# A change to a kernel

A Trainium2 kernel in raw Bass. Each change is traced through the code before it is run; then its result is given, and at the end why.

## The inputs

From the reference program:

~~~python
kernel_name = 'mk_prb_d1_jaxref_r4_4b6281'
~~~

The reference program's inputs, by name, type and shape:

~~~text
L0_attn_hidden_states: float32 [1, 2048, 512]
L0_attn_in_proj_w: float32 [2048, 512]
L0_attn_conv_w: float32 [1024, 4]
L0_attn_conv_b: float32 [1024]
L0_attn_x_proj_w: float32 [64, 1024]
L0_attn_dt_proj_w: float32 [1024, 32]
L0_attn_dt_proj_b: float32 [1024]
L0_attn_A: float32 [1024, 16]
L0_attn_D: float32 [1024]
L0_attn_out_proj_w: float32 [512, 1024]
L0_ffn_gate_w: float32 [64, 512]
L0_ffn_w_gate: float32 [64, 512, 352]
L0_ffn_w_up: float32 [64, 512, 352]
L0_ffn_w_down: float32 [64, 352, 512]
L0_ffn_sw_gate: float32 [512, 704]
L0_ffn_sw_up: float32 [512, 704]
L0_ffn_sw_down: float32 [704, 512]
~~~

## The kernel

This version passes the check below. Parts that the changes do not touch are left out, as marked.

~~~python
from contextlib import ExitStack
import concourse.bass as bass
from concourse import mybir
F32 = mybir.dt.float32
I32 = mybir.dt.int32
U32 = mybir.dt.uint32
F32R = mybir.dt.float32r
ALU = mybir.AluOpType
ACT = mybir.ActivationFunctionType
AX = mybir.AxisListType.X
P = 128
T, H = 2048, 512
KH = H // P
CH = 512
NCH = T // CH
TJ = CH // P
DI, NS, RANK, TAPS = 1024, 16, 32, 4
ND = DI // P
STEPS = NCH * ND
E, TOPK, CAP, I = 64, 6, 64, 352
# ... lines 21 to 25 left out
XS = H + E
ROWS = T + CAP
GS = 2
NG = NS // GS
EPS = 1e-5
HD = P // 2
NB = 4
DB = P // NB
# ... lines 34 to 42 stand in the diff
def stage1(nc, io, keep):
    with ExitStack() as ctx:
        def sb(name, shape, dt=F32):
            return ctx.enter_context(nc.sbuf_tensor(name, shape, dt))
        def ps(name, shape):
            return ctx.enter_context(nc.psum_tensor(name, shape, F32))
        def sem(name):
            return ctx.enter_context(nc.semaphore(name))
        ssm, ident, gidx, sidx = keep["ssm"], keep["ident"], keep["gidx"], keep["sidx"]
        x, win, tile_in = keep["diag"], keep["C"], keep["tile_in"]
        sel, sel4, BT, diag = keep["sel"], keep["sel4"], keep["BT"], keep["diag"]
        wp = [sb(f"w_in_parts_{n}", [P, 2, KH * P], F32R) for n in ("hi", "lo")]
        xp = [sb(f"xT_parts_{n}", [P, 2, KH, CH], F32R) for n in ("hi", "lo")]
        dtr0, dtx = keep["dtr0"], keep["dtx"]
# ... lines 57 to 86 left out
        zl0, r0 = (wu_flat[:, TOPK * TJ * E + n * CH:TOPK * TJ * E + (n + 1) * CH] for n in range(2))
# ... lines 88 to 98 left out
        sz = sb("silu_gate", [P, 2, CH])
        pT = ps("p_xT", [P, KH, CH])
# ... lines 101 to 122 left out
        s_dt0ps, s_z0, s_dt0, s_spread = sem("first_dt_in_psum"), sem("first_softplus_parts"), sem("first_dt_ready"), sem("first_dt_spread")
        s_lid, s_lps2, s_idx = sem("lists_ready"), sem("lists_in_psum"), sem("lists_stored")
        s_xTs, s_btps, s_bt = sem("xnT_stored"), sem("BT_in_psum"), sem("BT_ready")
# ... lines 126 to 131 left out
        bank = {tile: n % 2 for n, tile in enumerate(order)}
        XT_CUT = 5
# ... lines 134 to 137 left out
        def _(sp):
# ... lines 139 to 161 left out
            for c in range(NCH):
# ... lines 163 to 168 left out
                if c == NCH - 1:
# ... lines 170 to 175 left out
                    for b in range(NB):
                        for p in range(NB):
                            sp.dma_start(dtr0[DB * p:DB * p + DB, b, :], zl0[DB * b:DB * b + DB, :]).then_inc(s_spread, 16)
                for h in range(2):
# ... lines 180 to 185 left out
                    own = slice(0, XT_CUT) if h == 0 else slice(XT_CUT, ND)
                    sp.wait_ge(s_xt, ND * c + own.stop)
                    sp.dma_start(xt_v[c][:, own, :], xt[:, own, :]).then_inc(s_xts, 16)
                sp.wait_ge(s_ssm, c + 1)
                for h in range(2):
                    own = slice(c * CH + h * CH // 2, c * CH + (h + 1) * CH // 2)
                    sp.dma_start(io["ts_d"][c][:, h * CH // 2:(h + 1) * CH // 2], ssm[E * h:E * h + RANK, :]).then_inc(s_bcs, 16)
                    sp.dma_start(io["bc_d"][:, own], ssm[E * h + RANK:E * h + E, :]).then_inc(s_bcs, 16)
                if c == NCH - 1:
                    sp.wait_ge(s_val, NCH)
                    sp.wait_ge(s_spread, 16 * NB * NB)
                    sp.wait_ge(s_dt0, 2)
# ... lines 198 to 204 left out
                if c == NCH - 3:
                    sp.dma_start(keep["A"][:, :, :], io["A"]).then_inc(keep["s_par"], 16)
                    sp.dma_start(keep["D"][:, :], io["D"]).then_inc(keep["s_par"], 16)
                    sp.dma_start(keep["dt_b"][:, :], io["dt_b"]).then_inc(keep["s_par"], 16)
# ... lines 209 to 219 left out
        def _(pool):
            pool.memset(zero[:, :], 0.0).then_inc(s_z, 1)
            pool.memset(ident[:, :], 0.0).then_inc(s_ident, 1)
# ... lines 223 to 226 left out
            pool.iota(eioi[:, :, :], [[0, TJ], [1, E]], base=0, channel_multiplier=0).then_inc(s_const, 1)
            pool.iota(tioi[:, :], [[-P, NCH * TJ]], base=T, channel_multiplier=-1).then_inc(s_const, 1)
            pool.iota(sioi[:, :], [[1, CAP]], base=0, channel_multiplier=0).then_inc(s_const, 1)
            pool.memset(BT[:, NCH * BTC:], 0.0).then_inc(keep["s_sel"], 1)
# ... lines 231 to 235 left out
            def w_lo(c, n):
                half, d = order[n]
# ... lines 238 to 243 left out
            def first_diagonals(k):
                pool.wait_ge(s_bt, 1)
                pool.wait_ge(s_xn, 2 * TJ)
                pool.tensor_tensor(diag[:, k, :].rearrange("p (a r) -> p a r", a=ND), sel[:, :].unsqueeze(1).to_broadcast([P, ND, HD]),
                                   BT[:, k * ND:k * ND + ND].unsqueeze(2).to_broadcast([P, ND, HD]), ALU.mult).then_inc(keep["s_diag"], 1)
            def first_dt():
                pool.wait_ge(s_z0, 4)
# ... lines 251 to 259 stand in the diff
            pool.tensor_tensor(sel4[:, :], sel[:, 0:DB], sel[:, DB:HD], ALU.add).then_inc(keep["s_sel"], 1)
            for c in range(NCH):
                for n in range(2 * ND):
                    w_lo(c, n)
# ... lines 264 to 272 left out
            for a in range(2):
                pool.dma_start(io["moe"][a * ROWS + T:(a + 1) * ROWS, :], io["moe"][a * ROWS:a * ROWS + CAP, :]).then_inc(keep["s_sc"], 16)
                pool.wait_ge(keep["s_sc"], 16 * a + 16)
        @block.vector
        def _(dve):
# ... lines 278 to 289 left out
            def ln_stats(c):
# ... lines 291 to 297 left out
                dve.tensor_scalar(vare[:, :], mv[:, :, 1], EPS, None, ALU.add).then_inc(s_var, 1)
            def ln_norm(c):
# ... lines 300 to 302 left out
                for j in range(TJ):
                    dve.tensor_scalar(xs[:, j, 0:H], x[:, c * TJ + j, :],
                                      mv[:, j, 0:1], rstd[:, j:j + 1], ALU.subtract, ALU.mult).then_inc(s_xn, 1)
# ... lines 306 to 314 left out
            def softmax_shift(c):
# ... lines 316 to 318 left out
                dve.tensor_tensor(sh[:, :, :], lg, mx[:, :].unsqueeze(2).to_broadcast([P, TJ, E]), ALU.subtract).then_inc(s_sh, 1)
            def scores(c):
# ... lines 321 to 325 left out
                dve.tensor_tensor(xs[:, :, H:XS], ex[:, :, :], rs[:, :].unsqueeze(2).to_broadcast([P, TJ, E]), ALU.mult).then_inc(s_sc, 1)
# ... lines 327 to 399 left out
            dve.tensor_copy(lid2[:, CAP:2 * CAP], lidx[NP:E, :]).then_inc(s_lid, 1)
            dve.tensor_copy(lid2s[:, 0:CAP], lidx[0:NP, :]).then_inc(s_lid, 1)
            dve.tensor_scalar(lid2s[:, CAP:2 * CAP], lidx[NP:E, :], float(ROWS), None, ALU.add).then_inc(s_lid, 1)
# ... lines 403 to 409 left out
        def _(act):
            act.wait_ge(s_w, 64)
            def w_hi(c, n):
# ... lines 413 to 415 left out
                half, d = order[n]
# ... lines 417 to 419 left out
                act.activation(wp[0][:, n % 2, :], win[:, tile, :], ACT.Copy).then_inc(s_whi, 1)
            def take_xT(c):
# ... lines 422 to 424 left out
                act.activation(xnT[:, :, :], pT[:, :, :], ACT.Copy).then_inc(s_xnT, 1)
                act.activation(xp[0][:, c % 2, :, :], pT[:, :, :], ACT.Copy).then_inc(s_xhi, 1)
            def first_tap(c, d):
# ... lines 428 to 430 left out
                act.activation(xt[:, d, :], pIn[bank["x", d]][:, :], ACT.Identity, bias=cb[:, d:d + 1],
                               scale=cw[:, d, TAPS - 1:TAPS]).then_inc(s_acc, 1)
# ... lines 433 to 435 left out
            def silu_gate(c, d):
# ... lines 437 to 440 left out
                act.activation(sz[:, d % 2, :], pIn[bank["gate", d]][:, :], ACT.Silu).then_inc(s_sz, 1)
            def take_V(c):
                act.wait_ge(s_vps, c + 1)
                if c > 0:
# ... lines 445 to 451 stand in the diff
                act.wait_ge(s_dt0ps, 1)
                act.wait_ge(keep["s_par"], 48)
                b = keep["dt_b"][:, 0:1]
                act.activation(zl0, pT[:, 1, :], ACT.Abs, bias=b).then_inc(s_z0, 1)
                act.activation(r0, pT[:, 1, :], ACT.Relu, bias=b).then_inc(s_z0, 1)
                act.wait_ge(s_z0, 2)
                act.activation(zl0, zl0, ACT.Exp, scale=-1.0).then_inc(s_z0, 1)
                act.wait_ge(s_z0, 3)
                act.activation(zl0, zl0, ACT.Ln, bias=1.0).then_inc(s_z0, 1)
# ... lines 461 to 463 left out
            for c in range(NCH):
                act.wait_ge(s_conv, ND * c + ND)
                act.activation(xr[:, :, 0:TAPS - 1], xr[:, :, CH:CH + TAPS - 1], ACT.Copy).then_inc(s_halo, 1)
# ... lines 467 to 471 left out
                act.activation(lT[:, :], pL[:, 0:CH // 2], ACT.Copy).then_inc(s_lT, 1)
# ... lines 473 to 478 left out
                act.activation(ex[:, :, :], sh[:, :, :], ACT.Exp).then_inc(s_ex, 1)
# ... lines 480 to 508 left out
                act.activation(ssm[:, :], pL[:, 0:CH // 2], ACT.Copy).then_inc(s_ssm, 1)
# ... lines 510 to 513 left out
        def _(pe):
# ... lines 515 to 533 left out
            def in_proj(c, n):
                half, d = order[n]
# ... lines 536 to 540 left out
                for at, (p, q, k) in enumerate(parts):
                    ins = pe.matmul(pIn[n % 2][:, :], wp[p][:, n % 2, k * P:(k + 1) * P], xp[q][:, c % 2, k, :],
                                    start=at == 0, stop=at == len(parts) - 1)
                ins.then_inc(s_in if half == "x" else s_zps, 1)
            def turn_BC(c):
                pe.wait_ge(s_ssm, c + 1)
# ... lines 547 to 557 stand in the diff
                    pe.wait_ge(s_V, c)
                for j in range(TJ):
                    r = slice(E * (j // 2), E * (j // 2) + E)
                    ins = pe.transpose(lg[:, j, :], lT[r, (j % 2) * P:(j % 2 + 1) * P], ident[r, r])
# ... lines 562 to 564 left out
            def turn_ranks(c):
                pe.wait_ge(s_val, c + 1)
                for j in range(TJ):
                    ins = pe.transpose(pV[:, j * P:(j + 1) * P], val[:, j, :], ident[:, :])
# ... lines 569 to 571 left out
            for c in range(NCH):
# ... lines 573 to 591 left out
                if c == NCH - 2:
                    pe.wait_ge(tile_in.s_wdt, 32)
                    pe.wait_ge(s_xhi, NCH)
                    pe.matmul(pT[:, 1, :], tile_in.wdt[:, :], tile_in.ts[:, :], start=True, stop=True).then_inc(s_dt0ps, 1)
# ... lines 596 to 599 left out
            pe.transpose(pL_scatter, lid2s[:, :], ident[0:NP, 0:NP]).then_inc(s_lps2, 1)
def stages2and3(nc, io, keep):
    with ExitStack() as ctx:
        def sb(name, shape, dt=F32):
            return ctx.enter_context(nc.sbuf_tensor(name, shape, dt))
        def ps(name, shape):
            return ctx.enter_context(nc.psum_tensor(name, shape, F32))
        def sem(name):
            return ctx.enter_context(nc.semaphore(name))
        ident, sel, sel4, gidx, sidx = keep["ident"], keep["sel"], keep["sel4"], keep["gidx"], keep["sidx"]
        diag, Cb, A, Dp, dtb = keep["diag"], keep["C"], keep["A"], keep["D"], keep["dt_b"]
        tile_in, BT, load_C, load_xT = keep["tile_in"], keep["BT"], keep["load_C"], keep["load_xT"]
        wdt, ts, xa = tile_in.wdt, tile_in.ts, tile_in.xa
        s_par, s_xa, s_wdt, s_diag, s_C = keep["s_par"], tile_in.s_xa, tile_in.s_wdt, keep["s_diag"], keep["s_C"]
        wg, wu, s_wg, s_wu = tile_in.wg, tile_in.wu, tile_in.s_wg, tile_in.s_wu
        gb, yo, si = (keep[n] for n in ("gated", "expert_y", "scatter_rows"))
# ... lines 616 to 639 stand in the diff
        s_wd = sem("w_down_loaded")
        s_xg = sem("tokens_gathered")
        s_gi, s_si = sem("gather_rows_set"), sem("scatter_rows_set")
        s_dtps, s_za, s_zr, s_ze, s_zl, s_dt, s_dtc = (
            sem("dt_in_psum"), sem("dt_abs_ready"), sem("dt_relu_ready"), sem("dt_exp_ready"), sem("dt_ln_ready"),
            sem("dt_ready"), sem("dt_copied"))
        s_dtr = [sem(f"dt_block{b}_loaded") for b in range(NB)]
        s_dtx, s_dxTps, s_dxT = sem("dtx_ready"), sem("dtxT_in_psum"), [sem(f"dtxT_ready{h}") for h in range(2)]
        s_bps, s_dA, s_scan, s_hc, s_sum, s_cry = (sem("dBx_in_psum"), sem("dA_ready"), sem("scan_done"), sem("hc_ready"),
# ... lines 649 to 654 left out
        s_past = sem("wait_passed2")
        s_sz, s_xD, s_g, s_c0 = sem("silu_gate_loaded"), sem("x_times_D_ready"), sem("gated_ready"), sem("buffers_cleared")
        CLEARED = 7
        shared = [w[:, :, :, :].rearrange("p a k i -> p (a k i)").rearrange("p (k i) -> p k i", i=ISH) for w in (wg, wu)]
# ... lines 659 to 666 stand in the diff
        pGs, pUs = ([pB[:, b, n * CH:(n + 1) * CH] for b in range(2)] for n in range(2))
        pO = [pY, pG, pU, pM]
        rows = [min(P, ISH - m * P) for m in range(NI)]
        NK = ND + NI
        def at_rows(m):
            return slice(P - ITAIL, P) if m == NI - 1 else slice(0, P)
        tiles = [(gc[:, d, :], wo[:, d, :]) for d in range(ND)] + [(hs[at_rows(m), m, :], swd[at_rows(m), m, :]) for m in range(NI)]
        def w_parts(part, m, a):
            if m == NI - 1:
                return wparts[m % 2][:, 2 * part, :, ITAIL * a:ITAIL * a + ITAIL]
# ... lines 677 to 691 left out
        block = ctx.enter_context(nc.Block())
        @block.sync
        def _(sp):
            sp.sem_inc(s_gst, 32)
            sp.sem_inc(s_sz, 16)
            def load_wd(i):
                for m, (at, k) in enumerate(IK):
                    sp.dma_start(wd[0:k, :, m, :], io["w_down"][i][:, at:at + k, :].rearrange("a p h -> p a h")).then_inc(s_wd, 16)
            def spread_dt(n):
# ... lines 701 to 707 stand in the diff
            for i in range(STEPS):
                c, d = i // ND, i % ND
                sp.wait_ge(s_dtps, i + 2)
                if i + 2 < STEPS:
                    tile_in.load_dt(sp, i + 2)
# ... lines 713 to 715 left out
                if i + 1 < STEPS:
                    tile_in.load_gate(sp, i + 1)
                else:
                    sp.dma_start(wg[:, :, :, :].rearrange("p a k i -> p (a k i)"), io["sw_gate"]).then_inc(s_w3[0], 16)
                sp.wait_ge(s_hc, NG * ND * c + 5)
                if c + 1 < NCH:
                    load_C(sp, c + 1, d)
# ... lines 723 to 729 stand in the diff
                sp.dma_start(io["g_d"][i], gb[:, 1 - i % 2, :]).then_inc(s_gst, 16)
                sp.wait_ge(s_ups, i + 2)
                if i + 1 < STEPS:
                    tile_in.load_up(sp, i + 1)
# ... lines 734 to 736 left out
                if i + 2 < STEPS:
                    tile_in.load_xa(sp, i + 2)
# ... lines 739 to 742 left out
                if i + 1 == STEPS:
                    sp.dma_start(wo, io["w_out"]).then_inc(s_wo, 16)
            sp.wait_ge(s_hc, NG * STEPS + 4)
            sp.wait_ge(s_gst, 16 * (STEPS + 2))
            sp.dma_start(gc, g_v[0]).then_inc(s_gc, 16)
# ... lines 748 to 755 left out
            for b in range(NB):
                sp.wait_ge(s_dtr[b], 16 * NB * STEPS)
# ... lines 758 to 773 left out
            for c in range(1, NCH):
                sp.wait_ge(s_kused, NK * c + 2)
                sp.dma_start(gc, g_v[c]).then_inc(s_gc, 16)
# ... lines 777 to 781 left out
        def _(pool):
            def gather_rows(n, u):
                pool.tensor_copy(gi[:, u:u + 1], gidx[:, n:n + 1] if isinstance(n, int) else gidx[:, bass.ds(n, 1)]).then_inc(s_gi, 1)
            def gather(n, u):
                pool.wait_ge(s_gi, n + 1)
                pool.sem_inc(s_past, 1)
                pool.indirect_dma_start(xg[:, :], None, io["xn_d"],
                                        bass.IndirectOffsetOnAxis(ap=gi[:, u:u + 1].bitcast(U32), axis=0)).then_inc(s_xg, 16)
            def scatter_rows(n, u):
                pool.wait_ge(s_sc, 16 * n + 16)
                pool.tensor_copy(si[:, u:u + 1], sidx[:, n - 1:n] if isinstance(n, int) else sidx[:, bass.ds(n - 1, 1)]).then_inc(s_si, 1)
            def scatter(n, u):
# ... lines 794 to 797 left out
                pool.indirect_dma_start(io["moe"], bass.IndirectOffsetOnAxis(ap=si[:, u:u + 1].bitcast(U32), axis=0),
                                        yo[:, u, :], None, compute_op=ALU.add).then_inc(s_sc, 16)
# ... lines 800 to 804 left out
            with pool.Fori(0, NCH // 2) as cc:
                for cp in range(2):
                    c = 2 * cc + cp
                    with pool.Fori(0, ND // 2) as j:
                        for u in range(2):
                            i = ND * c + (2 * j + u)
                            pool.wait_ge(s_C, 32 * ND * c + 32 * ND)
                            for g in range(NG):
                                m, b, q = g // NB, g % NB, g % NBUF
                                if g == GATHER_AT:
                                    gather_rows(i + 1, 1 - u)
                                if g == SCATTER_AT:
                                    scatter_rows(i + 1, 1 - u)
# ... lines 818 to 824 stand in the diff
                                if g == SCATTER_AT:
                                    scatter(i, u)
            scatter(STEPS, 0)
# ... lines 828 to 830 left out
            with pool.Fori(0, NCH) as c:
                pool.wait_ge(s_xc, 48 * c + 48)
                pool.wait_ge(s_gu, NI * c + 1)
                for j in range(TJ):
                    pool.tensor_tensor(ma[:, j, :], ma[:, j, :], mb[:, j, :], ALU.add).then_inc(s_p1, 1)
                for j in range(TJ):
                    pool.wait_ge(s_p1, TJ * c + (j + 1))
                    own = xc[:, bass.ds(TJ * c + j, 1), :].rearrange("p a h -> p (a h)")
                    ins = pool.tensor_tensor(own, own, ma[:, j, :], ALU.add)
                ins.then_inc(s_base, 1)
# ... lines 841 to 847 stand in the diff
                dve.wait_ge(s_zl, n + 1)
                dve.tensor_tensor(pM[:, :], pM[:, :], zl, ALU.add).then_inc(s_dt, 1)
# ... lines 850 to 858 stand in the diff
                dve.wait_ge(s_sum, 2 * n + 2)
                dve.tensor_tensor(gb[:, u, :], pY[:, :], sz, ALU.mult).then_inc(s_g, 1)
            for s_first in (s_dt, s_dtx):
                dve.sem_inc(s_first, 1)
            dve.wait_ge(s_c0, CLEARED)
            dve.sem_inc(s_hc, 4)
            dve.sem_inc(s_hh, 1)
            for c in range(NCH):
                with dve.Fori(0, ND // 2) as j:
                    for u in range(2):
# ... lines 869 to 883 stand in the diff
                                next_dtx(i + 1, 1 - u)
                            if g == GATE_AT:
                                gate(i, 1 - u)
                            if g == X_LO_AT and c == NCH - 1 and u == 1:
                                dve.wait_ge(s_xhi, j + 1)
                                dve.tensor_tensor(xp[1][:, bass.ds(j, 1), :], xT[:, bass.ds(j, 1), :], xp[0][:, bass.ds(j, 1), :],
                                                  ALU.subtract).then_inc(s_xlo, 1)
                            if g == HH_AT:
                                dve.wait_ge(s_sg, i + 1)
                                dve.wait_ge(s_hTps, i + 1)
                                dve.tensor_tensor(hh[:, :], sg[:, :], pG[:, 0:I], ALU.mult).then_inc(s_hg, 1)
                            if g == HH_AT + 1:
                                dve.wait_ge(s_ups, i + 2)
                                dve.wait_ge(s_hg, i + 1)
                                dve.tensor_tensor(hh[:, :], hh[:, :], pU[:, 0:I], ALU.mult).then_inc(s_hh, 1)
# ... lines 899 to 915 left out
            def shared_and_out(c, last):
                for m in range(NI):
                    dve.wait_ge(s_sgs, NI * c + (m + 1))
                    r, pX = at_rows(m), pGs if m == NI - 1 else pUs
                    dve.tensor_tensor(hs[r, m, :], sgs[r, m % 2, :], pX[m % 2][r, :], ALU.mult).then_inc(s_hs, 1)
# ... lines 921 to 928 left out
                for j in range(TJ):
# ... lines 930 to 934 left out
                    dve.tensor_tensor(res[:, j % 2, :], xc[:, bass.ds(TJ * c + j, 1), :].rearrange("p a h -> p (a h)"), pO[j][:, :], ALU.add).then_inc(s_res, 1)
# ... lines 936 to 940 left out
        def _(act):
            act.preload_act_table_set("natural_log_exp_and_others")
            act.wait_ge(s_par, 48)
            def softplus_parts(n, d):
                act.wait_ge(s_dtps, n + 1)
                b = dtb[:, d:d + 1] if isinstance(d, int) else dtb[:, bass.ds(d, 1)]
                act.activation(zl, pM[:, :], ACT.Abs, bias=b).then_inc(s_za, 1)
                act.wait_ge(s_za, n + 1)
                act.sem_inc(s_past, 1)
                act.activation(pM[:, :], pM[:, :], ACT.Relu, bias=b).then_inc(s_zr, 1)
                act.activation(zl, zl, ACT.Exp, scale=-1.0).then_inc(s_ze, 1)
            def softplus_log(n):
                act.wait_ge(s_zr, n + 1)
                act.wait_ge(s_ze, n + 1)
                act.activation(zl, zl, ACT.Ln, bias=1.0).then_inc(s_zl, 1)
            def take_dt(n, used):
                act.wait_ge(s_dtx, n + 1)
                if used is not None:
                    for b in range(NB):
                        act.wait_ge(s_dtr[b], used)
                act.activation(dts, pM[:, :], ACT.Copy).then_inc(s_dtc, 1)
            def x_times_D(i, u, d):
                act.wait_ge(s_xa, 16 * i + 16)
                act.wait_ge(s_g, i + 1)
                act.activation(pY[:, :], xa[:, u, :], ACT.Copy, scale=d).then_inc(s_xD, 1)
            def take_dtxT(n, part, used):
# ... lines 967 to 969 left out
                own = slice(part * HD, part * HD + HD)
                act.activation(dtxT.rearrange("p (j d) -> p j d", j=JD)[:, :, own],
                               pM[:, :].rearrange("p (j d) -> p j d", j=JD)[:, :, own], ACT.Copy).then_inc(s_dxT[part], 1)
            def weight_outputs(n, u):
# ... lines 974 to 976 left out
                act.activation(yo[:, u, :], pG[:, :], ACT.Copy, scale=col).then_inc(s_yo, 1)
            def take_hT(n):
                act.wait_ge(s_hTps, n + 1)
                act.activation(rows2[:, 7, 0:len(IK) * P], pU[:, 0:len(IK) * P], ACT.Copy).then_inc(s_hT, 1)
# ... lines 981 to 983 left out
            act.wait_ge(s_c0, CLEARED)
            def steps(c, cp, j):
                    for u in range(2):
# ... lines 987 to 1006 stand in the diff
                                weight_outputs(i, u)
                                act.wait_ge(s_xTps, i + 1)
                                for a in range(2):
                                    r = slice(CAP * a, CAP * a + CAP)
                                    act.activation(wsc[r, bass.ds(i + 2, 1)], xg[r, bass.ds(i + (H + NP * a), 1)], ACT.Copy)
                                act.activation(rows2[:, 6, :], pU[:, :], ACT.Copy).then_inc(s_xT, 1)
                            if g == DT_COPY_AT:
                                take_dt(i + 1, 16 * NB * i + 16 * NB)
                            if g == SILU_AT:
                                act.wait_ge(s_gps, i + 2)
                                act.activation(sg[:, :], pG[:, 0:I], ACT.Exp, scale=-1.0).then_inc(s_se, 1)
                            if g == SILU_AT + 1:
# ... lines 1019 to 1022 left out
                                act.activation(sg[:, :], sg[:, :], ACT.Exp, scale=-1.0).then_inc(s_sg, 1)
                            if g == DIAG_AT and c == NCH - 1 and u == 1:
                                act.wait_ge(s_xT3, 16)
                                act.wait_ge(s_bps, NG * ND * c + 1)
                                act.activation(xp[0][:, bass.ds(j, 1), :], xT[:, bass.ds(j, 1), :], ACT.Copy).then_inc(s_xhi, 1)
# ... lines 1028 to 1039 left out
            def w_hi(m, a):
                act.activation(w_parts(0, m, a), shared[a][:, :, m * P:m * P + rows[m]], ACT.Copy).then_inc(s_whi, 1)
# ... lines 1042 to 1049 left out
            def k_hi(c, k):
# ... lines 1051 to 1055 left out
                for a, src in enumerate(tiles[k]):
                    act.activation(k_parts(0, k, a), src, ACT.Copy).then_inc(s_khi, 1)
            def x_hi(c):
                act.wait_ge(s_xT3, 16 * NCH)
                act.activation(xp[0], xT[:, bass.ds(KH * c, KH), :], ACT.Copy).then_inc(s_xhi, KH)
            def out_parts(c, last):
                for k in range(2, NK):
# ... lines 1063 to 1070 stand in the diff
            weight_outputs(STEPS, 0)
            silu(0, 0)
            take_hT(STEPS)
            silu(0, 1)
# ... lines 1075 to 1089 left out
        def _(pe):
# ... lines 1091 to 1094 left out
            pe.wait_ge(keep["s_sel"], 3)
            def dt_proj(n):
                pe.wait_ge(s_wdt, 32 * n + 32)
                pe.matmul(pM[:, :], wdt[:, :], ts[:, :], start=True, stop=True).then_inc(s_dtps, 1)
# ... lines 1099 to 1104 left out
            def dtx_T(n):
                pe.wait_ge(s_dtx, n + 1)
# ... lines 1107 to 1117 left out
            def transpose_h(n):
                pe.wait_ge(s_hh, n + 1)
                for m, (at, k) in enumerate(IK):
                    ins = pe.transpose(pU[0:k, m * P:(m + 1) * P], hh[:, at:at + k], ident[:, :])
                ins.then_inc(s_hTps, 1)
            def down(n):
                pe.wait_ge(s_hT, n + 1)
                pe.wait_ge(s_wd, 16 * len(IK) * (n + 1))
                for m, (at, k) in enumerate(IK):
                    for a in range(2):
                        r = slice(CAP * a, CAP * a + CAP)
                        ins = pe.matmul(pG[r, :], hT[0:k, m, r], wd[0:k, a, m, :], start=m == 0, stop=m == len(IK) - 1)
                ins.then_inc(s_yps, 1)
# ... lines 1131 to 1153 stand in the diff
            pe.wait_ge(s_c0, CLEARED)
            for c in range(NCH):
                cp = c % 2
                with pe.Fori(0, ND) as d:
# ... lines 1158 to 1160 left out
                    dBx(i, cp, 0)
# ... lines 1162 to 1212 left out
            pe.wait_ge(s_scan, NG * STEPS + 3)
# ... lines 1214 to 1216 left out
            pe.wait_ge(s_scan, NG * STEPS + 4)
# ... lines 1218 to 1234 left out
        sb = lambda name, shape: ctx.enter_context(nc.sbuf_tensor(name, shape, F32))
# ... lines 1236 to 1238 left out
        self.xa = sb("xt_for_dtx", [P, 2, CH])
# ... lines 1240 to 1254 left out
def layer_kernel(nc, io):
    with ExitStack() as ctx:
        sb = lambda name, shape, dt=F32: ctx.enter_context(nc.sbuf_tensor(name, shape, dt))
        sem = lambda name: ctx.enter_context(nc.semaphore(name))
        with ExitStack() as own:
            dtr0 = own.enter_context(nc.sbuf_tensor("dt_blocks_even", [P, NB, CH], F32))
            diag = own.enter_context(nc.sbuf_tensor("B_diagonals", [P, 2 * ND, CH], F32))
        wparts0 = sb("shared_w_parts_even", [P, 2 * 2, KH, P], F32R)
        x_parts = sb("x_parts", [P, 2 * KH, CH], F32R)
        h_rows = sb("shared_h_rows", [P, ND, CH])
        keep = {
# ... lines 1266 to 1268 left out
            "dtx": sb("dt_x", [P, CH]),
            "x_parts": x_parts,
            "h_rows": h_rows,
            "ident": sb("identity", [P, P]),
            "sel": sb("half_identity", [P, HD]),
            "sel4": sb("sum_over_states", [P, DB]),
# ... lines 1275 to 1278 left out
            "A": sb("A_par", [P, ND, NS]),
            "D": sb("D_par", [P, 2 * ND]),
            "dt_b": sb("dt_bias", [P, ND + 1]),
            "tile_in": TileInputs(nc, io, ctx),
# ... lines 1283 to 1291 left out
        def load_C(sp, c, a):
            m, own = a // 2, slice(c * CH, c * CH + CH)
            for p in (2 * (a % 2), 2 * (a % 2) + 1):
                row = NS + NM * p + m
                sp.dma_start(keep["C"][p * DB:p * DB + DB, NM * (c % 2) + m, :], io["bc_d"][row:row + 1, own].to_broadcast([DB, CH])).then_inc(keep["s_C"], 16)
        def load_xT(sp, c):
            sp.dma_start(keep["C"][:, KH * c:KH * c + KH, :], io["xnT_d"][c]).then_inc(keep["s_xT3"], 16)
        keep.update(load_C=load_C, load_xT=load_xT)
        with ExitStack() as first:
            keep["ssm"] = first.enter_context(nc.sbuf_tensor("x_proj_out", [2 * E, CH // 2], F32))
# ... lines 1302 to 1308 left out
def kernel(**inputs):
# ... lines 1310 to 1316 left out
    col = lambda a: np.ascontiguousarray(a.reshape(ND, P).T)
# ... lines 1318 to 1320 left out
    by_residue = [xpw[:RANK]] + [xpw[RANK + at + p:RANK + at + NS:NB] for at in (0, NS) for p in range(NB)]
    arrays = {
        "x": v["hidden_states"].reshape(T, H),
        "w_in": tiled(wi.T).reshape(P, KH, 2 * ND, P).transpose(0, 2, 1, 3).reshape(P, 2 * ND, KH * P),
        "conv_w": tiled(v["conv_w"]),
        "conv_b": col(v["conv_b"]),
# ... lines 1327 to 1333 stand in the diff
        "w_gate": pairs(v["w_gate"]), "w_up": pairs(v["w_up"]),
        "w_down": np.concatenate([pairs(v["w_down"])[:1], pairs(v["w_down"])]),
        "sw_gate": tiled(v["sw_gate"]).reshape(P, -1), "sw_up": tiled(v["sw_up"]).reshape(P, -1), "sw_down": v["sw_down"],
# ... lines 1337 to 1340 left out
    for name, shape in (("xn_d", (ROWS, XS)), ("moe", (2 * ROWS, H)), ("xt_d", (STEPS, P, CH)), ("sz_d", (STEPS, P, CH)),
                        ("g_d", (STEPS + 1, P, CH)), ("bc_d", (2 * NS, T)), ("ts_d", (NCH, RANK, CH)),
# ... lines 1343 to 1348 left out
~~~

## The check

Each version is built for the chip and then run in the instruction-level simulator with its race detector on. The run must end, and the outputs must be finite and agree with the reference within bounds. A version can fail by a data race, a semaphore race, a deadlock, NaN or inf, wrong values, a read of memory that it has not written, or a refusal by the build. The simulator fills memory that was never written with NaN and refuses most reads of bytes that still belong to an earlier tile.

## Change 1, to the kernel above

~~~diff
--- before.py
+++ after.py
@@ -34,9 +34,10 @@
 NM = NS // NB
 JD = 4
 BTC = JD * NS
+CT = CH // 2
 GATHER_AT, SCATTER_AT = 0, 4
-DT_AT, GATE_AT, HH_AT = 1, 3, 5
-WEIGHT_AT, SOFTPLUS_AT, SILU_AT, DT_COPY_AT, DIAG_AT = 2, 3, 4, 5, 6
+DT_AT, GATE_AT, HH_AT = 2, 3, 5
+WEIGHT_AT, SOFTPLUS_AT, SILU_AT, DT_COPY_AT, DIAG_AT = 2, 4, 4, 5, 6
 X_LO_AT, X_HI_AT = 4, 5
 NBUF = 4
 assert NP == STEPS
@@ -251,9 +252,11 @@
                 pool.tensor_tensor(zl0, r0, zl0, ALU.add).then_inc(s_dt0, 1)
                 pool.wait_ge(tile_in.s_xa, 32)
                 pool.wait_ge(s_dt0, 1)
-                by_row = "p (i j r) -> p i j r"
-                pool.tensor_tensor(dtx[:, :].rearrange("p (j i r) -> p i j r", i=2, j=JD), zl0.rearrange(by_row, i=2, j=JD),
-                                   tile_in.xa[:, 0, :].rearrange(by_row, i=2, j=JD), ALU.mult).then_inc(s_dt0, 1)
+                for th in range(2):
+                    own = slice(CT * th, CT * th + CT)
+                    ins = pool.tensor_tensor(dtx[:, own].rearrange("p (j h r) -> p h j r", j=2, h=2), zl0[:, own].rearrange("p (h j r) -> p h j r", h=2, j=2),
+                                             tile_in.xa[:, 0, own].rearrange("p (h j r) -> p h j r", h=2, j=2), ALU.mult)
+                ins.then_inc(s_dt0, 1)
             rstds(0)
             pool.tensor_tensor(sel[:, :], ident[:, 0:P // 2], ident[:, P // 2:P], ALU.add).then_inc(keep["s_sel"], 1)
             pool.wait_ge(keep["s_sel"], 2)
@@ -445,7 +448,7 @@
                     act.wait_ge(s_list, c)
                 act.activation(V[:, CAP:], pV, ACT.Copy).then_inc(s_V, 1)
             def take_BT(c):
-                act.wait_ge(s_btps, c + 1)
+                act.wait_ge(s_btps, 2 * c + 2)
                 act.activation(BT[:, c * BTC:c * BTC + BTC].rearrange("p (j n) -> p j n", j=JD),
                                pT[:, 0, 0:JD * E].rearrange("p (j e) -> p j e", j=JD)[:, :, RANK:RANK + NS], ACT.Copy).then_inc(s_bt, 1)
             def first_softplus():
@@ -547,11 +550,13 @@
                 if c < NCH - 1:
                     pe.wait_ge(s_xhi, c + 2)
                 for j in range(JD):
+                    th, r = j // 2, slice(E * (j // 2), E * (j // 2) + E)
                     for h in range(2):
-                        r = slice(E * h, E * h + E)
-                        ins = pe.matmul(pT[r, 0, j * E:j * E + E], ssm[r, j * HD:j * HD + HD], ident[r, r],
-                                        start=True, stop=True)
-                ins.then_inc(s_btps, 1)
+                        at = h * P + (j % 2) * HD
+                        ins = pe.matmul(pT[E * h:E * h + E, 0, j * E:j * E + E], ssm[r, at:at + HD], ident[r, r], start=True, stop=True)
+                    if j % 2 == 1:
+                        ins.then_inc(s_btps, 1)
+                        pe.wait_ge(s_btps, 2 * c + th + 1)
             def turn_logits(c):
                 pe.wait_ge(s_lT, c + 1)
                 if c > 0:
@@ -616,24 +621,26 @@
         s_gst, s_sc = keep["s_gst"], keep["s_sc"]
         wd = sb("w_down_pair", [P, 2, len(IK), H])
         rows2 = sb("step_rows", [P, 2 * TJ, CH])
-        zl, dts, dtxT, sz = (rows2[:, n, :] for n in range(4))
+        zl, dtxT, sz = (rows2[:, n, :] for n in (0, 2, 3))
+        dts = zl
         xgT = rows2[:, 6, :].rearrange("p (k s) -> p k s", k=KH)
         hT = rows2[:, 7, 0:len(IK) * P].rearrange("p (m s) -> p m s", m=len(IK))
         with ExitStack() as own:
-            dtr1 = own.enter_context(nc.sbuf_tensor("dt_blocks_odd", [P, NB, CH], F32))
-            dA = own.enter_context(nc.sbuf_tensor("dA", [P, NBUF, GS, CH], F32))
+            dA12 = own.enter_context(nc.sbuf_tensor("dA", [P, 3 * NM, CH], F32))
         wparts1 = sb("shared_w_parts_odd", [P, 2 * 2, KH, P], F32R)
-        dtr, wparts, dtx = [keep["dtr0"], dtr1], [keep["wparts0"], wparts1], keep["dtx"][:, :]
+        dtr, wparts, dtx = keep["dtr0"], [keep["wparts0"], wparts1], keep["dtx"][:, :]
         kparts = sb("out_operand_parts", [P, 2 * 4, CH], F32R)
-        hb = sb("state", [P, NBUF, GS, CH])
-        hc = [sb("h_times_C", [P, NB, GS, CH])[:, :, :, :], Cb[:, ND:, :].rearrange("p (b s) t -> p b s t", s=GS)]
+        dA3 = sb("dA_last", [P, CH])
+        dA = [dA12[:, n, :] for n in range(3 * NM)] + [rows2[:, n, :] for n in (1, 4, 5)] + [dA3[:, :]]
+        hb = sb("state", [P, NBUF, NM, CT])
+        hc = [sb("h_times_C", [P, NB, NM, CT])[:, :, :, :], Cb[:, ND:, :].rearrange("p (b u) (s t) -> p b (u s) t", u=2, s=2)]
         carry = sb("state_carry", [P, ND + STEPS, NS])
         xg = sb("tokens_of_pair", [P, XS])
         sg = sb("sigmoid_g", [P, I])
         hh = sb("expert_h", [P, I])
         wsc = sb("score_of_slot", [P, STEPS + 2])
         gi = sb("gather_rows", [P, 2], I32)
-        pB = ps("p_dBx", [P, 2, GS * CH])
+        pB = ps("p_dBx", [P, 2, NM * CT])
         pY = ps("p_y", [P, CH])
         pG, pU = ps("p_g", [P, CH]), ps("p_u", [P, CH])
         pM = ps("p_dt", [P, CH])
@@ -659,8 +666,8 @@
         xT = xc = keep["C"]
         xp = [keep["x_parts"][:, KH * n:KH * n + KH, :] for n in range(2)]
         hs, sgs = keep["h_rows"][:, 0:NI, :], keep["h_rows"][:, NI:, :]
-        gc = hb[:, :, :, :].rearrange("p q s t -> p (q s) t")
-        wo = hc[0].rearrange("p b s t -> p (b s) t")
+        gc = hb[:, :, :, :].rearrange("p q (u s) t -> p (q u) (s t)", u=2)
+        wo = hc[0].rearrange("p b (u s) t -> p (b u) (s t)", u=2)
         swd = wd[:, :, :, :].rearrange("p a m h -> p (a m) h")
         ma, mb = rows2[:, 0:TJ, :], rows2[:, TJ:2 * TJ, :]
         res = gb
@@ -701,7 +708,7 @@
                 sp.wait_ge(s_dtc, n + 1)
                 for b in range(NB):
                     for p in range(NB):
-                        sp.dma_start(dtr[n % 2][DB * p:DB * p + DB, b, :], dts[DB * b:DB * b + DB, :]).then_inc(s_dtr[b], 16)
+                        sp.dma_start(dtr[DB * p:DB * p + DB, b, :], dts[DB * b:DB * b + DB, :]).then_inc(s_dtr[b], 16)
             for b in range(NB):
                 sp.sem_inc(s_dtr[b], 16 * NB)
             load_wd(0)
@@ -723,7 +730,7 @@
                 elif d < 1:
                     load_xT(sp, d)
                 if i + 1 < STEPS:
-                    sp.wait_ge(s_dA, NG * i + 1)
+                    sp.wait_ge(s_dA, NB * i + NB)
                     spread_dt(i + 1)
                 sp.wait_ge(s_g, i + 1)
                 sp.dma_start(sz[:, :], io["sz_d"][i]).then_inc(s_sz, 16)
@@ -818,7 +825,7 @@
                                 pool.wait_ge(s_sum, 2 * i + (m + 1))
                                 pool.wait_ge(s_scan, NG * i + (g + 5))
                                 pool.tensor_tensor(hc[m][:, b, :, :], hb[:, q, :, :],
-                                                   Cb[:, NM * cp + GS * m:NM * cp + GS * m + GS, :], ALU.mult).then_inc(s_hc, 1)
+                                                   Cb[:, NM * cp:NM * cp + NM, CT * m:CT * m + CT], ALU.mult).then_inc(s_hc, 1)
                                 if g == GATHER_AT:
                                     pool.wait_ge(s_xT, i + 1)
                                     gather(i + 1, 1 - u)
@@ -841,7 +848,7 @@
         @block.vector
         def _(dve):
             dve.sem_inc(s_scan, 4)
-            for t in (carry[:, :, :], hb[:, :, :, CH - 1], pY[:, :], pG[:, :]):
+            for t in (carry[:, :, :], hb[:, :, :, CT - 1], pY[:, :], pG[:, :]):
                 dve.memset(t, 0.0).then_inc(s_c0, 1)
             dve.wait_ge(s_par, 48)
             def next_dt(n):
@@ -850,9 +857,11 @@
             def next_dtx(n, u):
                 dve.wait_ge(s_xa, 16 * n + 16)
                 dve.wait_ge(s_dt, n + 1)
-                by_row = "p (i j r) -> p i j r"
-                dve.tensor_tensor(dtx.rearrange("p (j i r) -> p i j r", i=2, j=JD), pM[:, :].rearrange(by_row, i=2, j=JD),
-                                  xa[:, u, :].rearrange(by_row, i=2, j=JD), ALU.mult).then_inc(s_dtx, 1)
+                for th in range(2):
+                    own = slice(CT * th, CT * th + CT)
+                    ins = dve.tensor_tensor(dtx[:, own].rearrange("p (j h r) -> p h j r", j=2, h=2), pM[:, own].rearrange("p (h j r) -> p h j r", h=2, j=2),
+                                            xa[:, u, own].rearrange("p (h j r) -> p h j r", h=2, j=2), ALU.mult)
+                ins.then_inc(s_dtx, 1)
             def gate(n, u):
                 dve.wait_ge(s_gst, 16 * n + 16)
                 dve.wait_ge(s_sz, 16 * n + 16)
@@ -869,15 +878,19 @@
                         i = ND * c + (2 * j + u)
                         for g in range(NG):
                             dve.wait_ge(s_hc, NG * i + (g + 1))
-                            dve.wait_ge(s_cry, NG * i + (g + 1))
-                            dve.wait_ge(s_dA, NG * i + (g + 1))
+                            th, b = g // NB, g % NB
+                            if th == 0:
+                                dve.wait_ge(s_cry, NB * i + (b + 1))
+                                dve.wait_ge(s_dA, NB * i + (b + 1))
+                            else:
+                                dve.wait_ge(s_scan, NG * i + (b + 5))
                             dve.wait_ge(s_bps, NG * i + (g + 2))
-                            for s in range(GS):
-                                n = GS * g + s
+                            for s in range(NM):
+                                n = NM * b + s
+                                first = carry[:, bass.ds(i, 1), n:n + 1].rearrange("p a b -> p (a b)") if th == 0 else hb[:, b, s, CT - 1:CT]
                                 ins = dve.tensor_tensor_scan(
-                                    hb[:, g % NBUF, s, :], dA[:, g % NBUF, s, :],
-                                    pB[:, g % 2, :].rearrange("p (t s) -> p s t", s=GS)[:, s, :],
-                                    carry[:, bass.ds(i, 1), n:n + 1].rearrange("p a b -> p (a b)"), ALU.mult, ALU.add)
+                                    hb[:, b, s, :], dA[n][:, CT * th:CT * th + CT],
+                                    pB[:, g % 2, :].rearrange("p (t s) -> p s t", s=NM)[:, s, :], first, ALU.mult, ALU.add)
                             ins.then_inc(s_scan, 1)
                             if g == DT_AT:
                                 next_dt(i + 1)
@@ -987,20 +1000,19 @@
                         i = ND * c + (2 * j + u)
                         d = 2 * j + u
                         for g in range(NG):
-                            q, b = g % NBUF, g % NB
-                            row, at = (i + (ND - 1), g + NG - NBUF) if g < NBUF else (i + ND, g - NBUF)
                             if g == SOFTPLUS_AT:
                                 softplus_parts(i + 1, d + 1)
                                 softplus_log(i + 1)
-                            act.wait_ge(s_scan, NG * i + (g + 1))
-                            act.activation(carry[:, bass.ds(row, 1), GS * at:GS * at + GS].rearrange("p a b -> p (a b)"),
-                                           hb[:, q, :, CH - 1], ACT.Copy).then_inc(s_cry, 1)
                             if g < NB:
+                                act.wait_ge(s_scan, NG * i + (g + 1))
+                                act.activation(carry[:, bass.ds(i + (ND - 1), 1), NM * g:NM * g + NM].rearrange("p a b -> p (a b)"),
+                                               hb[:, g, :, CT - 1], ACT.Copy).then_inc(s_cry, 1)
                                 act.wait_ge(s_dtr[g], 16 * NB * i + 16 * NB)
-                            for s in range(GS):
-                                ins = act.activation(dA[:, q, s, :], dtr[u][:, b, :], ACT.Exp,
-                                                     scale=A[:, bass.ds(d, 1), GS * g + s:GS * g + s + 1].rearrange("p a b -> p (a b)"))
-                            ins.then_inc(s_dA, 1)
+                                for s in range(NM):
+                                    n = NM * g + s
+                                    ins = act.activation(dA[n], dtr[:, g, :], ACT.Exp,
+                                                         scale=A[:, bass.ds(d, 1), n:n + 1].rearrange("p a b -> p (a b)"))
+                                ins.then_inc(s_dA, 1)
                             if g == 1:
                                 take_dtxT(i, 1, NG * i + 1)
                             if g == WEIGHT_AT:
@@ -1063,8 +1075,10 @@
                     k_hi(c, k)
                     if k == X_HI_AT and not last:
                         x_hi(c + 1)
-            act.wait_ge(s_dA, NG * STEPS)
+            act.wait_ge(s_dA, NB * STEPS)
             for m in range(2):
+                if m == 1:
+                    act.wait_ge(s_scan, NG * STEPS + 1)
                 for a in range(2):
                     act.wait_ge(s_w3[a], 16)
                     w_hi(m, a)
@@ -1131,23 +1145,23 @@
             def dBx(i, cp, g):
                 pe.wait_ge(s_scan, NG * i + (g + 3))
                 pe.sem_inc(s_past, 1)
-                m, b = g // NB, g % NB
-                out = pB[:, g % 2, :].rearrange("p (i j r s) -> p i j s r", i=2, j=JD, s=GS)
-                for j in range(JD):
+                th, b = g // NB, g % NB
+                out = pB[:, g % 2, :].rearrange("p (h j r s) -> p h j s r", h=2, j=2, s=NM)
+                for j in (2 * th, 2 * th + 1):
                     for half in range(2):
                         k = slice(HD * half, HD * half + HD)
                         for p in range(NB):
-                            at = (p % 2 * NM + GS * m) * HD
-                            ins = pe.matmul(out[DB * p:DB * p + DB, half, j, :, :], dtxT[k, j * P + DB * b:j * P + DB * b + DB],
-                                            diag[k, ND * cp + 2 * j + p // 2, at:at + GS * HD].rearrange("k (s r) -> k s r", s=GS),
+                            at = p % 2 * NM * HD
+                            ins = pe.matmul(out[DB * p:DB * p + DB, half, j % 2, :, :], dtxT[k, j * P + DB * b:j * P + DB * b + DB],
+                                            diag[k, ND * cp + 2 * j + p // 2, at:at + NM * HD].rearrange("k (s r) -> k s r", s=NM),
                                             start=True, stop=True)
                 ins.then_inc(s_bps, 1)
             def sum_states(i, m, steps_ago):
                 pe.wait_ge(s_hc, NG * i + (NB * m + 8 - NG * steps_ago))
-                for s in range(GS):
+                for s in range(NM):
                     for b in range(NB):
-                        ins = pe.matmul(pY[DB * b:DB * b + DB, :], sel4[:, :], hc[m][:, b, s, :],
-                                        start=False, stop=m == 1 and s == GS - 1, skip_group_check=True)
+                        ins = pe.matmul(pY[DB * b:DB * b + DB, CT * m:CT * m + CT], sel4[:, :], hc[m][:, b, s, :],
+                                        start=False, stop=s == NM - 1, skip_group_check=True)
                 ins.then_inc(s_sum, 1)
             pe.sem_inc(s_dtps, 1)
             dtx_T(0)
@@ -1327,7 +1341,7 @@
         "w_x_proj": tiled(np.concatenate(by_residue).T),
         "w_dt": wdt,
         "dt_b": np.concatenate([dtb, dtb[:, :1]], axis=1),
-        "A": v["A"].reshape(ND, NB, DB, NM // GS, GS, NB).transpose(5, 2, 0, 3, 1, 4).reshape(P, ND, NS),
+        "A": v["A"].reshape(ND, NB, DB, NM, NB).transpose(4, 2, 0, 1, 3).reshape(P, ND, NS),
         "D": np.concatenate([col(v["D"])] * 2, axis=1),
         "w_out": tiled(v["out_proj_w"].T),
         "w_router": tiled(v["gate_w"].T),
~~~

### Trace

1. Hunks in order.
- Constants: adds CT=256, moves DT_AT 1→2 and SOFTPLUS_AT 3→4.
- `first_dt`: dtx layout, in two 256-column parts.
- `take_BT` waits `2*c+2`.
- `turn_BC`: four matmuls per time half, pT bank 0, s_btps twice per chunk.
- Buffers: dts becomes zl (rows2[0]). dtr is single. dA is 16 rows: 12 in dA12, rows2 1, 4, 5, and dA_last. hb, hc and pB are [.., NM, CT].
- gc and wo: views only.
- sp: one dtr, s_dA target NB*i+NB.
- pool: Cb slice. DVE: memset at CT-1, `next_dtx` layout, scan loop.
- ACT: carry and dA only for g<4; tail waits.
- PE: dBx and sum_states. Host: A order.

2. Time layout. `next_dtx` puts time th*256+h*128+j*64+r at column th*256+j*128+h*64+r. Transposed block j'=2th+j then has partitions (h r). `turn_BC` takes ssm partitions 64*th, column h*128+(j%2)*64, which is time th*256+h*128+(j%2)*64, into partitions 64h, column block j. The two agree. dBx writes "(h j r s)", local time h*128+j*64+r. `first_dt` uses the same form, so step 0 agrees too.

3. State order. diag row 2j+p//2 at offset (p%2)*256 holds BT columns n=4p+s. The x_proj rows are ordered by residue, so this is state p+4s. A becomes reshape(ND,NB,DB,NM,NB) transposed to (p,DB,ND,b,s), giving n=4b+s. The scan uses `n = NM * b + s`. Cb slot NM*cp+s holds row NS+NM*p+s. All three name the same state.

4. PSUM in dBx. pB[:, g%2] is 1024 floats, two banks. h strides 2*64*4=512 floats, exactly one bank, so row tile 0 (half 0) and row tile 64 (half 1) write different banks. One output is 4*64=256 floats, inside a bank. The diag slice is 256 wide.

5. PSUM in turn_BC. Could row tiles 0 and 64 meet in bank 0? Now th=0 and th=1 both write partitions 0-63 and 64-127, where the PSUM page warns that different row tiles in one bank × quadrant collide. After j=1 the code does `ins.then_inc(s_btps, 1)` and `pe.wait_ge(s_btps, 2 * c + th + 1)`: c=0 waits 1, then 2; c=3 waits 7, then 8. Inside one th both matmuls share a row tile. `take_BT` waits 2, 4, 6, 8. No shown line waits on s_btps otherwise. The operands (ssm and ident both at r) start on the same partitions.

6. Scan semaphores, s_scan starting at 4. Scan (i,g) completes as 8i+g+5. For th=1, `dve.wait_ge(s_scan, NG * i + (b + 5))` names scan (i,b), whose last column is the scalar. That scalar lies inside the bytes the same instruction writes, at its last column; it is a [P,1] operand, and the vector pages describe such an operand as converted on load. The slot's pool read (i,b) is count 8i+b+5 of s_hc, and g=b+4 waits exactly that. For th=0, s_hc 8i+b+1 covers pool's (i-1,b+4), and s_cry 4i+b+1 covers ACT's read of hb[b].

7. Carry. ACT at (i,g<4) waits s_scan 8i+g+1, which is scan (i-1,g+4), and copies hb[:, g, :, 255] to row i+7. Step i-1+8 reads row i+7. At i=0 it copies memset zeros to row 7. At i=31 it writes row 38 of 40.

8. dA reuse. ACT writes dA rows 4g..4g+3 for step i after scan (i-1,g+4), their last reader. DVE waits s_dA 4i+b+1. th=1 reads them with no further wait, but DVE already passed that count at th=0.

9. dtr single: spread(i+1) overwrites it. sp waits `s_dA, NB * i + NB`, so all 16 Exp reads of step i are finished; ACT step i+1 waits s_dtr[g] at 64*(i+2). For i=30 that is s_dA 124. No stale read.

10. zl shared with dts. Softplus(i+1) writes zl at g=4 of step i, while spread(i) may still read it. ACT at g=0..3 waited all four s_dtr at 64*(i+1), which is spread(i) complete. With the old SOFTPLUS_AT=3, s_dtr[3] would not yet have been waited for by that point, so the move matters. take_dt(i+1) overwrites zl after s_dtx i+2, which follows DVE's read of zl.

11. ACT is less throttled: the s_scan waits at g≥4 are gone. Does sg need one? DVE reads sg of step i-1 at its g=5, and ACT's g=3 wait already includes scan (i-1,7). For the next chunk's diag half, the same wait covers dBx (8c-1,7). take_dt and the softplus keep their own waits.

12. Cycle over DT_AT. DVE after scan (i,2) waits s_zl i+2. ACT reaches softplus(i+1) at g=4 after g=3, which needs only scan (i-1,7) and s_dtr. Softplus stands before silu in g=4. DVE's gate (g=3) then follows. A cycle would arise if ACT's x_times_D (needs s_g i+1) stood at g≤3, or PE's dtx_T(i+1) stood before dBx(i,2). Both placements are left out. dtx_T needs pM free after take_dt at ACT g=5, which makes an early place unlikely.

13. pY bits. sum_states now touches only half of the bank's columns and all matmuls have start=False. The product x*D comes from ACT, so every column's bit must be set by then. The old m=1 sum covered 512 columns; the new one covers 256-511. Columns 0-255 must be set from earlier. If stage 1's pIn[0] lies in bank 4 after the four banks of pT, its [P,512] matmuls set them all, but those allocation lines are left out. This stays open.

14. Tail aliases. dA12 is 24 KiB, the same as the former dtr1 plus dA; wparts1 lies over rows 0-3, kparts over rows 4-11. w_hi m=1 waits s_scan 8*32+1=257, scan (31,4), the last reader of rows 0-3. wparts0 lies over dtr0, covered by s_dA 128. kparts gets gc parts, and gc loads only after s_hc NG*STEPS+4, which follows every scan. ma and mb over rows2 are printed as first used after that same sp wait; their loads are in left-out lines following it.

15. Space and views. dA_last adds 2 KiB net; hb and hc keep 16 KiB each. The total cannot be formed. gc, wo and hc[1] merge contiguous strides (512,256) and have shapes [P,8,512] or [P,4,4,256]. rows2 4 and 5 have no other user in the printed step loop; left-out lines could hold one.

16. Weighing: the algebra, semaphore counts and bank placement close in every printed place. Open items are the pY bits for columns 0-255 (wrong values), the unseen placement of x_times_D and dtx_T (deadlock), and space. The riskiest new access is ACT's zl write over a buffer that DMAs read, closed by `act.wait_ge(s_dtr[g], 16 * NB * i + 16 * NB)` for g=0..3. The forecast is a pass.

Verdict before the run: it passes the check (chance of passing: 76 in 100).

### Result

The version passed the check.

## Why change 1 passed

A near version failed with a data race:

~~~text
PsumBankConflict: PSUM bank conflict (core 0): PE WRITE(p_xT) and the earlier PE WRITE(p_xT) both use PSUM bank 0, partitions 0-31, and nothing orders them: the earlier instruction is PE instruction #290 and engine PE is only synchronized with PE instructions through #256. PSUM collision: two Tensor Engine matmuls from different row tiles (stationary operands at SBUF partitions 0 and 64, tiling mode 64x128) write the same PSUM bank quadrant (partitions 0-127 and 0-127) without ordering. The PE array runs different row tiles of one tiling mode concurrently; on trn2 this is NRT error 1004 (PSUM_COLLISION) at 4 or more fp32 columns per matmul and silently wrong sums at 1-2 columns.
[cut]
~~~

From that version to this one (the hunks that bear on the fault; 4 others are left out):

~~~diff
--- before.py
+++ after.py
@@ -445,5 +449,5 @@
                 act.activation(V[:, CAP:], pV, ACT.Copy).then_inc(s_V, 1)
             def take_BT(c):
-                act.wait_ge(s_btps, c + 1)
+                act.wait_ge(s_btps, 2 * c + 2)
                 act.activation(BT[:, c * BTC:c * BTC + BTC].rearrange("p (j n) -> p j n", j=JD),
                                pT[:, 0, 0:JD * E].rearrange("p (j e) -> p j e", j=JD)[:, :, RANK:RANK + NS], ACT.Copy).then_inc(s_bt, 1)
@@ -547,7 +551,11 @@
                     pe.wait_ge(s_xhi, c + 2)
                 for j in range(JD):
-                    r = slice(E * (j // 2), E * (j // 2) + E)
-                    ins = pe.matmul(pT[:, 0, j * E:j * E + E], ssm[r, (j % 2) * P:(j % 2) * P + P], ident[r, r], start=True, stop=True)
-                ins.then_inc(s_btps, 1)
+                    th, r = j // 2, slice(E * (j // 2), E * (j // 2) + E)
+                    for h in range(2):
+                        at = h * P + (j % 2) * HD
+                        ins = pe.matmul(pT[E * h:E * h + E, 0, j * E:j * E + E], ssm[r, at:at + HD], ident[r, r], start=True, stop=True)
+                    if j % 2 == 1:
+                        ins.then_inc(s_btps, 1)
+                        pe.wait_ge(s_btps, 2 * c + th + 1)
             def turn_logits(c):
                 pe.wait_ge(s_lT, c + 1)
@@ -1133,5 +1147,5 @@
                 pe.sem_inc(s_past, 1)
                 th, b = g // NB, g % NB
-                out = pB[:, g % 2, :].rearrange("p (j h r s) -> p j h s r", j=2, h=2, s=NM)
+                out = pB[:, g % 2, :].rearrange("p (h j r s) -> p h j s r", h=2, j=2, s=NM)
                 for j in (2 * th, 2 * th + 1):
                     for half in range(2):
@@ -1139,5 +1153,5 @@
                         for p in range(NB):
                             at = p % 2 * NM * HD
-                            ins = pe.matmul(out[DB * p:DB * p + DB, j % 2, half, :, :], dtxT[k, j * P + DB * b:j * P + DB * b + DB],
+                            ins = pe.matmul(out[DB * p:DB * p + DB, half, j % 2, :, :], dtxT[k, j * P + DB * b:j * P + DB * b + DB],
                                             diag[k, ND * cp + 2 * j + p // 2, at:at + NM * HD].rearrange("k (s r) -> k s r", s=NM),
                                             start=True, stop=True)
~~~

The easiest place to break is `turn_BC`. The passing kernel fed row tile h from `ssm[r, ...]` and wrote `pT[r, 0, ...]`, so rows 0 and 64 landed in disjoint quadrants. The new time order takes rows E*(j // 2) yet fills all 128 partitions of pT bank 0, so rows 0 (j=0,1) and 64 (j=2,3) now share quadrants.

The near version wrote `pT[:, 0, j * E:j * E + E]` with nothing between j=1 and j=2. Its message names p_xT, bank 0, stationary partitions 0 and 64 and mode 64x128; the pair is likely j=1 and j=2. Disjoint columns do not help: the PSUM page and the message both count a bank × quadrant.

Here `ins.then_inc(s_btps, 1)` after j=1 and `pe.wait_ge(s_btps, 2 * c + th + 1)` hold row 64 until row 0 is done. Within one half both outputs use one row tile. `take_BT` waits `2 * c + 2`, the full count.

The same rule governs dBx, where the two halves are different row tiles. "p (h j r s)" puts the halves 2*64*4 = 512 floats apart, one bank. The near version's "p (j h r s)" put them 256 floats apart, in one bank. Its failure there was not run.

On a chip. No chip run of this version is shown, and a pass in the simulator leaves that open.

The trace in hindsight. The forecast was right. Step 5 decided it: it asked whether row tiles 0 and 64 meet in bank 0 and closed on the wait, with values 1, 2 and 7, 8; step 4 closed pB with the 512-float stride. Step 12 rested on left-out placements of x_times_D and dtx_T and on a guess ("unlikely"); step 13 on unseen PSUM allocation; steps 14 and 15 partly on left-out lines. The pass settles the space, and in the simulator the cycle and the pY bits of columns 0-255.

To carry over. When a change re-indexes matmuls that read SBUF partitions 0 and 64, list each one's row tile, tiling mode, PSUM bank and output quadrants; where two row tiles of one tiling mode share a bank and quadrant, even at disjoint columns, find the wait or explicit drain between them.
